# A change to a kernel

A Trainium2 kernel in raw Bass. Each change is traced through the code before it is run; then its result is given, and at the end why.

## The inputs

From the reference program:

~~~python
kernel_name = 'mk_gnn_resnorm_d2_gnn_r8_a479c0'
~~~

The reference program's inputs, by name, type and shape:

~~~text
x: float32 [1024, 768]
src: int32 [16384]
dst: int32 [16384]
L0_gnn_W1: float32 [768, 6144]
L0_gnn_a_src1: float32 [8, 768]
L0_gnn_a_dst1: float32 [8, 768]
L0_gnn_b1: float32 [6144]
L0_gnn_W2: float32 [6144, 768]
L0_gnn_a_src2: float32 [1, 768]
L0_gnn_a_dst2: float32 [1, 768]
L0_gnn_b2: float32 [768]
L1_gnn_W1: float32 [768, 768]
L1_gnn_b1: float32 [768]
L1_gnn_W2: float32 [768, 768]
L1_gnn_b2: float32 [768]
~~~

## The kernel

This version passes the check below. Parts that the changes do not touch are left out, as marked.

~~~python
import concourse.bass as bass
from concourse import mybir
from contextlib import ExitStack
F32 = mybir.dt.float32
F32R = mybir.dt.float32r
BF16 = mybir.dt.bfloat16
F16 = mybir.dt.float16
I16 = mybir.dt.int16
I32 = mybir.dt.int32
ALU = mybir.AluOpType
ACT = mybir.ActivationFunctionType
AX = mybir.AxisListType
P = 128
N = 1024
NB = N // P
D = 768
FB = D // P
HC = D // 2
H = 8
E = 16384
ET = E // P
HALF = N // 2
HNB = HALF // P
# ... lines 24 to 27 left out
NOT_LINKED = -1e30
# ... lines 29 to 31 left out
def split_products(nc, out, stationary, moving, first, last, grouped=True):
    (sh, sl), (mh, ml) = stationary, moving
    nc.tensor.matmul(out, sh, mh, start=first, stop=False, skip_group_check=not grouped)
    nc.tensor.matmul(out, sh, ml, start=False, stop=False, skip_group_check=not grouped)
    return nc.tensor.matmul(out, sl, mh, start=False, stop=last, skip_group_check=not grouped)
def gnn_resnorm(nc, x, src, dst, gat_w1, gat_a_src1, gat_a_dst1, gat_b1, gat_w2, gat_a_src2, gat_a_dst2, gat_b2,
# ... lines 38 to 40 left out
    def sem(name):
        held.append(nc.alloc_semaphore(name=f"{name}_{stage[0]}"))
        return held[-1]
# ... lines 44 to 48 left out
    with ctx:
        place = [SBUF_FROM]
        def sb(name, shape, dt, at=place):
            size = 2 if dt in (BF16, F16, I16) else 4
            for n in shape[1:]:
                size *= n
            t = nc.alloc_sbuf_tensor_at(name, shape, dt, offset=at[0])
            at[0] += -(-size // 32) * 32
            assert at[0] <= SBUF_TO, (name, at[0])
            return t
        countT = sb("countT", [P, NB, N], I16)
        ident = sb("ident", [P, P], F32)
        ones = sb("ones", [P, P], F32)
        zero_r = sb("zero_r", [P, P], F32R)
        src_logit = sb("src_logit", [P, H, NB], F32)
        src_logit02 = sb("src_logit02", [P, H, NB], F32)
        bias1 = sb("bias1", [P, H * FB], F32)
        dst_logit = sb("dst_logit", [P, H, NB], F32)
# ... lines 67 to 71 left out
        xh = sb("xh", [P, NB, D], F32R)
        xl = sb("xl", [P, NB, D], F32R)
        FREE_BESIDE_X = place[0]
        banks = [ctx.enter_context(nc.psum_tensor(f"bank{i}", [P, 512], F32)) for i in range(8)]
        logits_d = nc.dram_tensor("logits_scratch", [2 * H, N], F32, kind="Internal").ap()
        expo_d = nc.dram_tensor("expo_scratch", [2 * HNB, P], F32, kind="Internal").ap()
        logits2_d = nc.dram_tensor("logits2_scratch", [NB, P], F32, kind="Internal").ap()
        expo2_d = nc.dram_tensor("expo2_scratch", [2, NB, P], F32, kind="Internal").ap()
        dinv_d = nc.dram_tensor("dinv_scratch", [NB, P], F32, kind="Internal").ap()
        mask_d = nc.dram_tensor("mask_scratch", [P, NB * N], BF16, kind="Internal").ap()
        h2_d = nc.dram_tensor("h2_scratch", [N, D], F32, kind="Internal").ap()
        g_d = nc.dram_tensor("g_scratch", [N, D], F32, kind="Internal").ap()
        x1_d = nc.dram_tensor("x1_scratch", [N, D], F32, kind="Internal").ap()
# ... lines 85 to 87 left out
        hidden_to_rows(nc, ctx, sb, sem, FREE, banks, 1, locals())
        end_of_stage()
        x1 = second_attention(nc, ctx, sb, sem, FREE, banks, locals())
        graph_convolution(nc, ctx, sb, sem, banks, x1, locals())
def graph_and_logits(nc, sb, sem, FREE, banks, t):
    x, countT, ident, ones, zero_r, xh, xl = t["x"], t["countT"], t["ident"], t["ones"], t["zero_r"], t["xh"], t["xl"]
    src_logit, src_logit02, dst_logit, bias1 = t["src_logit"], t["src_logit02"], t["dst_logit"], t["bias1"]
    dinv, gcn_bias1, many_i, a2_cols = t["dinv"], t["gcn_bias1"], t["many_i"], t["a2_cols"]
    logits_d, dinv_d, mask_d, gat_w1 = t["logits_d"], t["dinv_d"], t["mask_d"], t["gat_w1"]
    at = [FREE]
# ... lines 98 to 110 stand in the diff
    edgeT = sb("edgeT", [P, 2, 2 * P], F32, at)
    quad_i = sb("quad_i", [P, P], I32, at)
    quad = sb("quad", [P, P], F32, at)
    quad_end = sb("quad_end", [P, P], F32, at)
    block_i = sb("block_i", [P, NB], I32, at)
    block_f = sb("block_f", [P, NB], F32, at)
    span = sb("span", [P, 2], F32, at)
    touch = sb("touch", [P, 2, NB], F32, at)
    touchT = sb("touchT", [P, 2, P], F32, at)
# ... lines 120 to 130 stand in the diff
    many = sb("many", [P, NB + 1], F32, at)
# ... lines 132 to 137 stand in the diff
    hot_free = [sem(f"hot_free{b}") for b in range(NB)]
    count_full, count_out, mask_done = sem("count_full"), sem("count_out"), sem("mask_done")
# ... lines 140 to 180 stand in the diff
        def _(pool):
            nc.gpsimd.memset(ident[:, :], 0.0).then_inc(const_g, 1)
            nc.gpsimd.iota(node_i[:, :], pattern=[[1, N]], base=0, channel_multiplier=0).then_inc(const_g, 1)
            nc.gpsimd.iota(quad_i[:, :], pattern=[[1, ET // 4], [0, 4]], base=0, channel_multiplier=0).then_inc(const_g, 1)
            nc.gpsimd.iota(block_i[:, :], pattern=[[P, NB]], base=0, channel_multiplier=0).then_inc(const_g, 1)
# ... lines 186 to 191 stand in the diff
            nc.vector.memset(ones[:, :], 1.0).then_inc(const_v, 1)
            dve.wait_ge(const_g, 5)
            nc.vector.tensor_copy(node_h[:, :], node_i[:, :]).then_inc(const_v, 1)
            nc.vector.tensor_copy(quad[:, :], quad_i[:, :]).then_inc(const_v, 1)
            nc.vector.tensor_copy(block_f[:, :], block_i[:, :]).then_inc(const_v, 1)
            dve.wait_ge(const_v, 5)
            nc.vector.tensor_scalar(quad_end[:, :], quad[:, :], -1.0, float(ET // 4), ALU.mult, ALU.add).then_inc(const_v, 1)
            nc.vector.tensor_scalar(zero_r[:, :], ones[:, :], 0.0, None, ALU.mult).then_inc(const_v, 1)
            dve.wait_ge(const_v, 7)
            nc.vector.tensor_scalar(quad[:, :], quad[:, :], 1.0, None, ALU.add).then_inc(const_v, 1)
# ... lines 202 to 210 left out
            nc.vector.tensor_tensor(touch[:, 0, :], touch[:, 0, :], touch[:, 1, :], ALU.mult).then_inc(span_done, 1)
# ... lines 212 to 216 left out
            nc.vector.tensor_tensor(touchT[0:NB, 0, :], banks[7][0:NB, 0:P], quad_end[0:NB, :], ALU.mult).then_inc(range_done, 1)
            nc.vector.tensor_tensor(touchT[0:NB, 1, :], banks[7][0:NB, 0:P], quad[0:NB, :], ALU.mult).then_inc(range_done, 1)
            dve.wait_ge(range_done, 2)
            nc.vector.tensor_reduce(range_f[0:NB, 0:1], touchT[0:NB, 0, :], AX.X, ALU.max).then_inc(range_done, 1)
            nc.vector.tensor_reduce(range_f[0:NB, 1:2], touchT[0:NB, 1, :], AX.X, ALU.max).then_inc(range_done, 1)
            dve.wait_ge(range_done, 4)
            nc.vector.tensor_scalar(range_f[0:NB, 0:1], range_f[0:NB, 0:1], 1.0, -1.0, ALU.max, ALU.mult).then_inc(range_done, 1)
            dve.wait_ge(range_done, 5)
            nc.vector.tensor_scalar(range_f[0:NB, 2:3], range_f[0:NB, 0:1], float(ET // 4), None, ALU.add).then_inc(range_done, 1)
            dve.wait_ge(range_done, 6)
            nc.vector.tensor_tensor(range_f[0:NB, 3:4], range_f[0:NB, 1:2], range_f[0:NB, 2:3], ALU.subtract).then_inc(range_done, 1)
            dve.wait_ge(range_done, 7)
            nc.vector.tensor_scalar(range_f[0:NB, 3:4], range_f[0:NB, 3:4], 1.0, None, ALU.max).then_inc(range_done, 1)
            dve.wait_ge(range_done, 8)
# ... lines 231 to 239 stand in the diff
                first_quad = dve.value_load(range_i[b:b + 1, 0:1], min_val=0, max_val=ET // 4 - 1)
                quads = dve.value_load(range_i[b:b + 1, 1:2], min_val=1, max_val=ET // 4)
                with dve.Fori(0, quads) as q:
                    for j in range(4):
                        tile = (q + first_quad) * 4 + j
                        dve.wait_ge(hot_free[b], q * 4 + (j + 1))
# ... lines 246 to 254 stand in the diff
            dve.wait_ge(deg_step, 2)
            nc.vector.tensor_scalar(many[:, 0:NB], deg[:, :], EXACT_COUNT, None, ALU.is_gt).then_inc(many_step, 1)
            dve.wait_ge(many_step, 1)
# ... lines 258 to 265 stand in the diff
            nc.vector.tensor_copy(logit[:, :, :], banks[6][:, 0:NB * 2 * H].rearrange("p (b r) -> p b r", b=NB)).then_inc(logit_done, 1)
            dve.wait_ge(logit_done, 1)
            by_head = logit[:, :, :].rearrange("p b (h k) -> p k h b", k=2)
            nc.vector.tensor_copy(src_logit[:, :, :], by_head[:, 0, :, :]).then_inc(logit_done, 1)
            nc.vector.tensor_scalar(src_logit02[:, :, :], by_head[:, 0, :, :], SLOPE, None, ALU.mult).then_inc(logit_done, 1)
            nc.vector.tensor_copy(dst_logit[:, :, :], by_head[:, 1, :, :]).then_inc(logit_done, 1)
        @block.scalar
        def _(act):
            def group_out(g):
                kind, n, i = g
                bank = banks[5 + group[g] % 3]
# ... lines 277 to 310 stand in the diff
            nc.scalar.copy(dinvT[:, :], banks[7][0:NB, 0:P]).then_inc(dinvT_done, 1)
            for i in range(2):
                act.wait_ge(logitT_full, i + 1)
                nc.scalar.copy(logitT[:, i * 512:(i + 1) * 512], banks[i][0:2 * H, :]).then_inc(logitT_done, 1)
        @block.tensor
        def _(pe):
            pe.wait_ge(const_g, 5)
            pe.wait_ge(edge_cast, 1)
            for i in range(2):
# ... lines 320 to 329 stand in the diff
            def turn(g):
                kind, n, i = g
                at = group[g]
                if at >= 3:
                    pe.wait_ge(turned_out, at - 2)
# ... lines 335 to 399 stand in the diff
                last.then_inc(logitT_full, 1)
            for b in range(NB):
                if b % 4 == 0:
                    pe.wait_ge(logitT_done, b // 4 + 1)
                last = nc.tensor.transpose(banks[6][:, b * 2 * H:(b + 1) * 2 * H], logitT[:, b * P:(b + 1) * P], ident[0:2 * H, 0:2 * H])
            last.then_inc(logit_full, 1)
STEPS = [("B", 0), ("B", 1)] + [s for k in range(2, FB) for s in (("C", k - 2), ("B", k))] + [("C", FB - 2), ("C", FB - 1)]
AT = {s: n for n, s in enumerate(STEPS)}
NS = len(STEPS)
RAW, PARTS = 3, 4
def attention_heads(nc, sb, sem, FREE, banks, t):
    countT, ident, ones, zero_r, xh, xl = t["countT"], t["ident"], t["ones"], t["zero_r"], t["xh"], t["xl"]
    src_logit, src_logit02, dst_logit, bias1 = t["src_logit"], t["src_logit02"], t["dst_logit"], t["bias1"]
    logits_d, expo_d, mask_d, h2_d = t["logits_d"], t["expo_d"], t["mask_d"], t["h2_d"]
    gat_w1, gat_w2 = t["gat_w1"], t["gat_w2"]
    at = [FREE]
# ... lines 416 to 422 left out
    wh = sb("wh", [P, PARTS, D], F32R, at)
    wl = sb("wl", [P, PARTS, D], F32R, at)
    wr = sb("wr", [P, RAW, D], F32, at)
# ... lines 426 to 435 left out
    mask = sb("mask_half", [P, HNB, N], BF16, at)
# ... lines 437 to 439 left out
    row_bc = nc.alloc_sbuf_tensor_at("row_bc", [P, N], F32, offset=e_at)
    yf = nc.alloc_sbuf_tensor_at("yf", [P, 2, HALF], F32, offset=e_at + 4 * N)
    junk = nc.alloc_sbuf_tensor_at("junk", [P, HNB, N], BF16, offset=r_at)
    rows = nc.alloc_sbuf_tensor_at("rows", [P, 2, D], F32, offset=r_at)
    cols = nc.alloc_sbuf_tensor_at("cols", [P, FB, HALF], F32, offset=h_at)
    U = 2 * H
    w_in = [sem(f"w_in{i}") for i in range(RAW)]
# ... lines 447 to 462 left out
    cols_done, rows_turned, rows_done, cols_saved = sem("cols_done"), sem("rows_turned"), sem("rows_done"), sem("cols_saved")
    rows_saved = [sem(f"rows_saved{i}") for i in range(2)]
    def units(engine, unit):
        with engine.Fori(0, H - 1) as h:
            unit(h, 0, h, (0, h + 1), False)
        unit(H - 1, 0, H - 1, (1, 0), False)
        unit(H, 1, 0, (1, 1), True)
        with engine.Fori(1, H - 1) as h:
            unit(h + H, 1, h, (1, h + 1), False)
        unit(U - 1, 1, H - 1, None, False)
    def work_bank(kind, k=0):
        at = {"sums": 0, "A": 1 + k + (k >= 3), "exponents": 4, "B": 8 + k}[kind]
        return banks[6 + at % 2]
    with nc.Block() as block:
        @block.sync
        def _(sp):
            def load_row(h):
                sp.dma_start(row_bc[:, :], logits_d[bass.ds(h * 2, 1), :].rearrange("a n -> (a n)").partition_broadcast(P)).then_inc(row_in, 16)
            def load_mask(half):
                sp.dma_start(mask[:, :, :].rearrange("p b n -> p (b n)"), mask_d[:, half * HNB * N:(half + 1) * HNB * N]).then_inc(mask_in, 16)
            def exponents_to_all(v):
# ... lines 484 to 486 left out
                sp.dma_start(expo_bc[:, :, :].rearrange("p k n -> p (k n)"), expo_d.rearrange("k p -> (k p)").partition_broadcast(P)).then_inc(expo_in, 16)
            def load_chunk(u, h, s):
                kind, k = STEPS[s]
                i = s % RAW
                sp.wait_ge(w_lo, u * NS + (s + 1))
                if kind == "B":
                    sp.dma_start(wr[:, i, :].rearrange("p (f c) -> p f c", f=FB),
                                 gat_w1[:, bass.ds(h * D + k * P, P)].rearrange("(f p) c -> p f c", p=P)).then_inc(w_in[i], 16)
                else:
                    sp.dma_start(wr[:, i, :], gat_w2[bass.ds(h * D + k * P, P), :]).then_inc(w_in[i], 16)
# ... lines 497 to 518 left out
        def _(pool):
            def sum_rows(v):
                for i in range(1, NB):
# ... lines 522 to 525 left out
                    nc.gpsimd.tensor_tensor(psum_rows[:, :], before, pf[:, i % 2, :], ALU.add).then_inc(p_sum, 1)
# ... lines 527 to 534 left out
        def _(act):
            def exponents_out(v):
                act.wait_ge(expoT_full, v + 1)
                nc.scalar.copy(expoT[:, :], work_bank("exponents")[0:2 * HNB, 0:P]).then_inc(expoT_out, 1)
# ... lines 539 to 542 left out
            def weight_high(v, i):
                act.wait_ge(p_full, v * NB + (i + 3))
                nc.scalar.copy(ph[:, i, :], pf[:, i % 2, :]).then_inc(p_hi, 1)
            def chunk_high(u, s):
                act.wait_ge(w_in[s % RAW], u * (NS // RAW * 16) + (s // RAW + 1) * 16)
                act.wait_ge(w_used, u * NS + (s + 1))
                nc.scalar.copy(wh[:, s % PARTS, :], wr[:, s % RAW, :]).then_inc(w_hi, 1)
            def unit(u, half, h, following, leaving):
                if leaving:
                    act.wait_ge(w_used, u * NS + PARTS)
                    for f in range(FB):
                        nc.scalar.copy(cols[:, f, :], banks[f][:, :]).then_inc(cols_done, 1)
                for f in range(FB):
# ... lines 556 to 558 left out
                    nc.scalar.copy(yh[:, f, :], yf[:, f % 2, :]).then_inc(y_hi, 1)
# ... lines 560 to 564 left out
                for s, (kind, k) in enumerate(STEPS):
                    if following and s < NB:
                        exponentials(u + 1, following[1], s)
                    if kind == "B":
# ... lines 569 to 573 left out
                        b = bias1[:, bass.ds(h * FB + k, 1)]
# ... lines 575 to 590 left out
        def _(dve):
            def exponents(v, half, h, ready=None):
                if ready:
                    ready()
                for c in range(HNB):
                    nc.vector.tensor_tensor_reduce(out=junk[:, c, :], in0=mask[:, c, :], in1=row_bc[:, :], scale=1.0, scalar=LOWEST,
                                                   op0=ALU.add, op1=ALU.max, accum_out=top[:, c:c + 1]).then_inc(top_sum, 1)
                dve.wait_ge(top_sum, v * HNB + HNB)
                ad = dst_logit[:, bass.ds(h, 1), half * HNB:(half + 1) * HNB].rearrange("p a c -> p (a c)")
                nc.vector.tensor_tensor(top[:, :], top[:, :], ad, ALU.add).then_inc(expo_step, 1)
                dve.wait_ge(expo_step, v * 4 + 1)
                nc.vector.scalar_tensor_tensor(out=top[:, :], in0=top[:, :], scalar=SLOPE, in1=top[:, :], op0=ALU.mult, op1=ALU.max).then_inc(expo_step, 1)
                dve.wait_ge(expo_step, v * 4 + 2)
                nc.vector.tensor_tensor(expo[:, 0, :], ad, top[:, :], ALU.subtract).then_inc(expo_step, 1)
                nc.vector.scalar_tensor_tensor(out=expo[:, 1, :], in0=ad, scalar=SLOPE, in1=top[:, :], op0=ALU.mult, op1=ALU.subtract).then_inc(expo_step, 1)
            def weight_products(v, half, i):
# ... lines 607 to 611 left out
                nc.vector.scalar_tensor_tensor(out=pf[:, i % 2, :], in0=e1[:, i % 2, :], scalar=1.0,
                                               in1=countT[:, i, half * HALF:(half + 1) * HALF], op0=ALU.min, op1=ALU.mult).then_inc(p_full, 1)
# ... lines 614 to 619 left out
            def unit(u, half, h, following, leaving):
                dve.wait_ge(den_full, u + 1)
                dve.wait_ge(y_out, u * FB + 1)
                nc.vector.tensor_scalar(rden[:, :], work_bank("sums")[:, :], DEN_EPS, None, ALU.add).then_inc(den_out, 1)
# ... lines 624 to 637 left out
                for f in range(FB + 1):
                    if f == 3 and leaving:
                        dve.wait_ge(top_sum, (u + 2) * HNB)
                        for b in range(HNB):
                            if b >= 2:
                                dve.wait_ge(rows_saved[b % 2], 16)
                            for i in range(2):
                                dve.wait_ge(rows_turned, 2 * b + i + 1)
                                nc.vector.tensor_copy(rows[:, b % 2, i * HC:(i + 1) * HC], banks[(2 * b + i) % FB][:, 0:HC]).then_inc(rows_done, 1)
                    if f < FB:
                        dve.wait_ge(y_full, u * FB + (f + 1))
                        dve.wait_ge(y_lo, u * FB + (f + 1))
                        nc.vector.tensor_tensor(yf[:, f % 2, :], work_bank("A", f)[:, :], rden[:, :], ALU.mult).then_inc(y_out, 1)
# ... lines 651 to 655 left out
                for s, (kind, k) in enumerate(STEPS):
                    if following and s < NB:
                        weight_products(u + 1, following[0], s)
                    if kind == "B":
                        dve.wait_ge(h_out, u * FB + (k + 3))
                        nc.vector.scalar_tensor_tensor(out=he[:, k % 2, :], in0=he[:, k % 2, :], scalar=1.0, in1=hr[:, k % 2, :],
                                                       op0=ALU.min, op1=ALU.add).then_inc(h_sum, 1)
# ... lines 663 to 688 left out
        def _(pe):
            def exponents_turned(v):
                pe.wait_ge(expo_step, v * 4 + 4)
                nc.tensor.transpose(work_bank("exponents")[0:2 * HNB, 0:P], expo[:, :, :].rearrange("p k c -> p (k c)"), ident[:, :]).then_inc(expoT_full, 1)
            def open_banks():
                for f in range(FB):
                    nc.tensor.matmul(banks[f][:, :], zero_r[:, :], xl[:, 0, 0:HALF], start=True, stop=False, skip_group_check=True)
            def close_banks():
                for f in range(FB):
                    last = nc.tensor.matmul(banks[f][:, :], zero_r[:, :], xl[:, 0, 0:HALF], start=False, stop=True, skip_group_check=True)
                return last
            def unit(u, half, h, following, leaving):
# ... lines 701 to 704 left out
                for f in range(FB):
                    if f == 1:
                        pe.wait_ge(den_out, u + 1)
                    elif f == 4 and following:
                        pe.wait_ge(expoT_out, u + 2)
                    elif f >= 2:
                        pe.wait_ge(y_out, u * FB + (f if f != 3 else f + 1))
                    fs = slice(f * P, (f + 1) * P)
                    for b in range(NB):
                        last = split_products(nc, work_bank("A", f)[:, :], (xh[:, b, fs], xl[:, b, fs]), (ph[:, b, :], pl[:, b, :]),
# ... lines 715 to 719 left out
                    if f == 2 and leaving:
                        pe.wait_ge(cols_done, FB)
                        for b in range(HNB):
                            for i in range(2):
# ... lines 724 to 726 left out
                                for j in range(3):
                                    last = nc.tensor.transpose(banks[n % FB][:, j * P:(j + 1) * P], cols[:, 3 * i + j, b * P:(b + 1) * P], ident[:, :])
# ... lines 729 to 732 left out
                for s, (kind, k) in enumerate(STEPS):
                    i = s % PARTS
                    pe.wait_ge(w_lo, u * NS + (s + 1 + RAW))
                    if kind == "B":
# ... lines 737 to 740 left out
                        for f in range(FB):
                            fs = slice(f * P, (f + 1) * P)
                            last = split_products(nc, work_bank("B", k)[:, :], (wh[:, i, fs], wl[:, i, fs]), (yh[:, f, :], yl[:, f, :]),
                                                  f == 0, f == FB - 1)
                    else:
                        pe.wait_ge(h_lo, u * FB + (k + 4))
                        for f in range(FB):
                            fs = slice(f * P, (f + 1) * P)
                            last = split_products(nc, banks[f][:, :], (wh[:, i, fs], wl[:, i, fs]), (hh[:, k % 3, :], hl[:, k % 3, :]),
# ... lines 750 to 758 left out
def hidden_to_rows(nc, ctx, sb, sem, FREE, banks, half, t):
    ident, h2_d = t["ident"], t["h2_d"]
    n = f"_{half}"
    at = [FREE]
    cols = sb("h2_cols" + n, [P, FB, HALF], F32, at)
    rows = sb("h2_rows" + n, [P, HNB, D], F32, at)
    cols_done, turned, rows_done, rows_out = (sem(s + n) for s in ("cols_done", "turned", "rows_done", "rows_out"))
    with nc.Block() as block:
        @block.scalar
        def _(act):
            for f in range(FB):
                nc.scalar.copy(cols[:, f, :], banks[f][:, :]).then_inc(cols_done, 1)
        @block.tensor
        def _(pe):
            pe.wait_ge(cols_done, FB)
            for b in range(HNB):
                pair = 2 * (b % 2)
                if b >= 2:
                    pe.wait_ge(rows_done, 2 * (b - 1))
                for i in range(2):
                    for j in range(3):
                        f = 3 * i + j
                        last = nc.tensor.transpose(banks[pair + i][:, j * P:(j + 1) * P], cols[:, f, b * P:(b + 1) * P], ident[:, :])
                    last.then_inc(turned, 1)
        @block.vector
        def _(dve):
            for b in range(HNB):
                for i in range(2):
                    dve.wait_ge(turned, 2 * b + i + 1)
                    nc.vector.tensor_copy(rows[:, b, i * HC:(i + 1) * HC], banks[2 * (b % 2) + i][:, 0:HC]).then_inc(rows_done, 1)
# ... lines 789 to 795 left out
def normalise(nc, dve, row, stats, moments, root, n, added, step, root_done):
    dve.wait_ge(added, 2 * n + 2)
    for i in range(2):
        nc.vector.bn_stats(stats[:, i, :], row[:, i * HC:(i + 1) * HC]).then_inc(step, 1)
# ... lines 800 to 802 left out
    nc.vector.tensor_scalar(root, moments[:, 1:2], LN_EPS, None, ALU.add).then_inc(step, 1)
    dve.wait_ge(root_done, n + 1)
    nc.vector.reciprocal(root, root).then_inc(step, 1)
    dve.wait_ge(step, NORM_STEPS * n + 5)
    nc.vector.tensor_scalar(row, row, moments[:, 0:1], root, ALU.subtract, ALU.mult).then_inc(step, 1)
def second_attention(nc, ctx, sb, sem, FREE, banks, t):
    x, countT, ident = t["x"], t["countT"], t["ident"]
    h2_d, mask_d, logits2_d, expo2_d = t["h2_d"], t["mask_d"], t["logits2_d"], t["expo2_d"]
    DX = D + 2
    at = [FREE]
    x1 = sb("x1", [P, NB, D], F32, at)
    b2_bc = sb("b2_bc", [P, D], F32, at)
    a2_bc = sb("a2_bc", [P, 2, D], F32, at)
    h2 = sb("h2", [P, 4, D], F32, at)
# ... lines 817 to 821 left out
    expo_bc = sb("expo2_bc", [P, 2, N], F32, at)
# ... lines 823 to 826 left out
    junk = [sb(f"junk2{i}", [P, N], BF16, at) for i in range(2)]
# ... lines 828 to 837 left out
    mask = nc.alloc_sbuf_tensor_at("mask2", [P, NB, N], BF16, offset=mask_at - 4 * NB * HALF * 4)
    in_sem = {k: sem("in2_" + k) for k in ("x", "b", "a", "mask", "row", "expo")}
    h2_in = [sem(f"h2_in{i}") for i in range(4)]
    logit_sum, g_hi, g_lo, g_one = sem("logit2_sum"), sem("g_hi"), sem("g_lo"), sem("g_one")
    xb_done, turned, turned_out, logits_out, small = (sem(n) for n in ("xb_done", "turned2", "turned2_out", "logits2_out", "small2"))
    top_sum, e_done, e_max, p_full, p_hi, p_lo = (sem(n) for n in ("top2_sum", "e2_done", "e2_max", "p2_full", "p2_hi", "p2_lo"))
    agg_full, bank_free, agg_step, norm_step, root_sem = (sem(n) for n in ("agg2_full", "agg2_free", "agg2_step", "norm1_step", "root1_done"))
    with nc.Block() as block:
        @block.sync
        def _(sp):
            for b in range(NB):
# ... lines 849 to 852 left out
                if b == 0:
                    sp.dma_start(a2_bc[:, 0, :], t["gat_a_src2"].rearrange("a c -> (a c)").partition_broadcast(P)).then_inc(in_sem["a"], 16)
                    sp.dma_start(a2_bc[:, 1, :], t["gat_a_dst2"].rearrange("a c -> (a c)").partition_broadcast(P)).then_inc(in_sem["a"], 16)
                if b == 3:
                    sp.dma_start(mask[:, :, :].rearrange("p b n -> p (b n)"), mask_d).then_inc(in_sem["mask"], 16)
                    sp.dma_start(x1[:, :, :], x.rearrange("(b p) f -> p b f", p=P)).then_inc(in_sem["x"], 16)
                    sp.dma_start(b2_bc[:, :], t["gat_b2"].partition_broadcast(P)).then_inc(in_sem["b"], 16)
            sp.wait_ge(turned_out, 1)
            sp.dma_start(logits2_d, logit2T[:, :]).then_inc(logits_out, 16)
            sp.wait_ge(logits_out, 16)
            sp.dma_start(row_bc[:, :], logits2_d.rearrange("b p -> (b p)").partition_broadcast(P)).then_inc(in_sem["row"], 16)
            sp.wait_ge(turned_out, 2)
            sp.dma_start(expo2_d.rearrange("k b p -> (k b) p"), expoT[:, :]).then_inc(logits_out, 16)
            sp.wait_ge(logits_out, 32)
            sp.dma_start(expo_bc[:, :, :].rearrange("p k n -> p (k n)"), expo2_d.rearrange("k b p -> (k b p)").partition_broadcast(P)).then_inc(in_sem["expo"], 16)
        @block.scalar
        def _(act):
            for b in range(NB):
                act.wait_ge(h2_in[b % 4], 16 * (b // 4 + 1))
                nc.scalar.copy(gh[:, b, 0:D], h2[:, b % 4, :]).then_inc(g_hi, 1)
            act.wait_ge(turned, 1)
            nc.scalar.copy(logit2T[:, :], banks[0][0:NB, 0:P]).then_inc(turned_out, 1)
            act.wait_ge(turned, 2)
            nc.scalar.copy(expoT[:, :], banks[1][0:2 * NB, 0:P]).then_inc(turned_out, 1)
            act.wait_ge(in_sem["expo"], 16)
            for half in range(2):
                for i in range(NB + 1):
# ... lines 880 to 886 left out
                    if i >= 1:
                        act.wait_ge(p_full, c)
                        nc.scalar.copy(ph[half][:, i - 1, :], pf[:, (i - 1) % 2, :]).then_inc(p_hi, 1)
# ... lines 890 to 893 left out
        def _(dve):
            nc.vector.tensor_scalar(gh[:, :, D:DX], ident[:, 0:2 * NB].rearrange("p (b c) -> p b c", c=2), 0.0, 1.0, ALU.mult, ALU.add).then_inc(g_one, 1)
            nc.vector.tensor_scalar(gl[:, :, D:DX], ident[:, 0:2 * NB].rearrange("p (b c) -> p b c", c=2), 0.0, None, ALU.mult).then_inc(g_one, 1)
            dve.wait_ge(in_sem["a"], 32)
            for b in range(NB):
                dve.wait_ge(h2_in[b % 4], 16 * (b // 4 + 1))
                for k in range(2):
                    if b >= 1:
                        dve.wait_ge(logit_sum, 2 * b + k - 1)
                    nc.vector.tensor_tensor_reduce(out=junk[k][:, 0:D], in0=h2[:, b % 4, :], in1=a2_bc[:, k, :], scale=1.0, scalar=0.0,
                                                   op0=ALU.mult, op1=ALU.add, accum_out=logit2[:, k, b:b + 1]).then_inc(logit_sum, 1)
                dve.wait_ge(g_hi, b + 1)
                nc.vector.tensor_tensor(gl[:, b, 0:D], h2[:, b % 4, :], gh[:, b, 0:D].bitcast(F32), ALU.subtract).then_inc(g_lo, 1)
            dve.wait_ge(logit_sum, 2 * NB)
            nc.vector.tensor_scalar(logit02[:, :], logit2[:, 0, :], SLOPE, None, ALU.mult).then_inc(small, 1)
            dve.wait_ge(in_sem["x"], 16)
            dve.wait_ge(in_sem["b"], 16)
            for b in range(NB):
                nc.vector.tensor_tensor(x1[:, b, :], x1[:, b, :], b2_bc[:, :], ALU.add).then_inc(xb_done, 1)
            dve.wait_ge(in_sem["row"], 16)
            dve.wait_ge(in_sem["mask"], 16)
            for b in range(NB):
                if b >= 2:
                    dve.wait_ge(top_sum, b - 1)
                nc.vector.tensor_tensor_reduce(out=junk[b % 2][:, :], in0=mask[:, b, :], in1=row_bc[:, :], scale=1.0, scalar=LOWEST,
                                               op0=ALU.add, op1=ALU.max, accum_out=top[:, b:b + 1]).then_inc(top_sum, 1)
            dve.wait_ge(top_sum, NB)
            nc.vector.tensor_tensor(top[:, :], top[:, :], logit2[:, 1, :], ALU.add).then_inc(small, 1)
            dve.wait_ge(small, 2)
            nc.vector.scalar_tensor_tensor(out=top[:, :], in0=top[:, :], scalar=SLOPE, in1=top[:, :], op0=ALU.mult, op1=ALU.max).then_inc(small, 1)
            dve.wait_ge(small, 3)
            nc.vector.tensor_tensor(expo[:, 0, :], logit2[:, 1, :], top[:, :], ALU.subtract).then_inc(small, 1)
            nc.vector.scalar_tensor_tensor(out=expo[:, 1, :], in0=logit2[:, 1, :], scalar=SLOPE, in1=top[:, :], op0=ALU.mult, op1=ALU.subtract).then_inc(small, 1)
            for half in range(2):
                for i in range(NB + 1):
                    c = half * NB + i
                    if i < NB:
# ... lines 931 to 935 left out
                        nc.vector.scalar_tensor_tensor(out=pf[:, i % 2, :], in0=e1[:, i % 2, :], scalar=1.0,
                                                       in1=countT[:, i, half * HALF:(half + 1) * HALF], op0=ALU.min, op1=ALU.mult).then_inc(p_full, 1)
# ... lines 938 to 940 left out
            for b in range(NB):
                left, right = banks[2 * (b % 4)], banks[2 * (b % 4) + 1]
                dve.wait_ge(agg_full, b + 1)
                nc.vector.tensor_scalar(rden[:, b:b + 1], right[:, HC:HC + 1], DEN_EPS, None, ALU.add).then_inc(agg_step, 1)
# ... lines 945 to 975 left out
def graph_convolution(nc, ctx, sb, sem, banks, x1, t):
    countT, ident, dinv, gcn_bias1 = t["countT"], t["ident"], t["dinv"], t["gcn_bias1"]
    dinv_d, g_d, x1_d, gcn_w1, gcn_w2, out = t["dinv_d"], t["g_d"], t["x1_d"], t["gcn_w1"], t["gcn_w2"], t["out"]
    at = [t["FREE"]]
# ... lines 980 to 983 left out
    xh = sb("gxh", [P, NB, D], F32R, at)
# ... lines 985 to 1006 left out
    w_in = [sem(f"gw_in{i}") for i in range(RAW)]
    w_hi, w_lo, w_used = sem("gw_hi"), sem("gw_lo"), sem("gw_used")
    x_f, x_hi, x_lo = sem("gx_f"), sem("gx_hi"), sem("gx_lo")
# ... lines 1010 to 1016 left out
    agg_full, added, norm_step, root_done, out_done = (sem(n) for n in ("gagg_full", "gadded", "gnorm_step", "groot_done", "gout_done"))
    CH = 2 * FB
    with nc.Block() as block:
# ... lines 1020 to 1185 left out
        def _(pe):
            pe.wait_ge(x_lo, NB)
            for half in range(2):
# ... lines 1189 to 1192 left out
                for f in range(FB):
# ... lines 1194 to 1197 left out
                    fs = slice(f * P, (f + 1) * P)
# ... lines 1199 to 1201 left out
                for k in range(FB):
# ... lines 1203 to 1210 left out
                    for f in range(FB):
                        fs = slice(f * P, (f + 1) * P)
# ... lines 1213 to 1262 left out
~~~

## The check

Each version is built for the chip and then run in the instruction-level simulator with its race detector on. The run must end, and the outputs must be finite and agree with the reference within bounds. A version can fail by a data race, a semaphore race, a deadlock, NaN or inf, wrong values, a read of memory that it has not written, or a refusal by the build. The simulator fills memory that was never written with NaN and refuses most reads of bytes that still belong to an earlier tile. The race detector takes semaphore waits and drains, with what follows from them, as order. Queue order serves between TensorE's matmuls and transposes, except in the row-tile case below; on another engine it does not order a compute instruction's write after an earlier compute instruction's read, whatever the distance. It also counts as data races, when nothing orders them, two engines on one PSUM bank and 32-partition quadrant, reads included; two matmuls from different row tiles of one tiling mode into one bank and quadrant; and two Pool instructions in which different Q7 cores both read or both write the same 16 partitions, the cores being counted from each operand's start partition. A wait on an engine's compute instruction covers its earlier compute instructions. Most reads of SBUF or PSUM bytes last written under another tensor's name are refused, padding included.

## Change 1, to the kernel above

~~~diff
--- before.py
+++ after.py
@@ -98,13 +98,16 @@
     xr = sb("pro_x", [P, NB, D], F32, at)
     xT = sb("pro_xT", [P, FB, N], F32, at)
     w = [sb(f"pro_w{i}", [P, FB, D], F32, at) for i in range(2)]
-    wT = sb("pro_wT", [P, 4, HC], F32, at)
+    a_bc = sb("a_bc", [P, 2, 2, D], F32, at)
+    product = sb("product", [P, 2, D], F32, at)
+    junk = sb("pro_junk", [P, 2, D], BF16, at)
     hot_src = [sb(f"hot_src{i}", [P, N], BF16, at) for i in range(4)]
     hot_dst = [sb(f"hot_dst{i}", [P, P], BF16, at) for i in range(4)]
     node_h = sb("node_h", [P, N], F16, at)
     node_i = nc.alloc_sbuf_tensor_at("node_i", [P, N], I32, offset=at[0])
+    logitT = nc.alloc_sbuf_tensor_at("logitT", [2 * H, N], F32, offset=at[0])
     count = [sb(f"count{i}", [P, N], F32, at) for i in range(2)]
-    mask = sb("mask", [P, NB, N], BF16, at)
+    mask = sb("mask", [P, 2, N], BF16, at)
     dinvT = nc.alloc_sbuf_tensor_at("dinvT", [NB, P], F32, offset=at[0])
     edge_i = sb("edge_i", [P, 2, P], I32, at)
     edge_f = sb("edge_f", [P, 2, P], F32, at)
@@ -120,11 +123,9 @@
     range_f = sb("range_f", [P, 4], F32, at)
     range_i = sb("range_i", [P, 2], I32, at)
     zero_b = sb("zero_b", [P, 512], BF16, at)
-    rows_in = sb("rows_in", [H * FB, 3, P], F32, at)
-    a_cols = sb("a_cols", [P, H * FB, 2], F32, at)
+    rows_in = sb("rows_in", [H * FB, P], F32, at)
     small_in = sb("small_in", [FB, 3, P], F32, at)
     v = sb("v", [P, FB, 2 * H], F32, at)
-    logitT = sb("logitT", [2 * H, N], F32, at)
     logit = sb("logit", [P, NB, 2 * H], F32, at)
     deg_parts = sb("deg_parts", [P, NB, 2], F32, at)
     deg = sb("deg", [P, NB], F32, at)
@@ -132,6 +133,8 @@
     edges_in, small_rows_in = sem("edges_in"), sem("small_rows_in")
     x_in = sem("x_in")
     w_in = [sem(f"w_in{i}") for i in range(2)]
+    a_in = [sem(f"a_in{i}") for i in range(2)]
+    product_full, product_sum, v_sum = sem("product_full"), sem("product_sum"), sem("v_sum")
     const_g, const_v, edge_cast, edgeT_full, edgeT_done = (sem(n) for n in ("const_g", "const_v", "edge_cast", "edgeT_full", "edgeT_done"))
     span_done, span_full, range_done = sem("span_done"), sem("span_full"), sem("range_done")
     hot_ready = [sem(f"hot_ready{b}") for b in range(NB)]
@@ -140,41 +143,42 @@
     turned, turned_out = sem("turned"), sem("turned_out")
     x_hi, x_lo = sem("x_hi"), sem("x_lo")
     cols_full, cols_done = sem("cols_full"), sem("cols_done")
-    head_done, v_full, v_done = sem("head_done"), sem("v_full"), sem("v_done")
     logitT_full, logitT_done, logit_full, logit_done, logits_out = (sem(n) for n in ("logitT_full", "logitT_done", "logit_full", "logit_done", "logits_out"))
-    deg_step, root_done, dinv_done, dinvT_full, dinvT_done, dinv_out, mask_out = (sem(n) for n in ("deg_step", "root_done", "dinv_done", "dinvT_full", "dinvT_done", "dinv_out", "mask_out"))
+    deg_step, root_done, dinv_done, dinvT_full, dinvT_done, dinv_out = (sem(n) for n in ("deg_step", "root_done", "dinv_done", "dinvT_full", "dinvT_done", "dinv_out"))
+    mask_out = [sem(f"mask_out{i}") for i in range(2)]
     many_step, many_full, many_done = sem("many_step"), sem("many_full"), sem("many_done")
-    XG, CG, WG = 2 * FB, 2, 2 * FB
-    order = [("x", g, 0) for g in range(XG)]
-    for b in range(NB + 1):
-        if b >= 1:
-            order += [("count", b - 1, i) for i in range(CG)]
-        if b < NB:
-            order += [("w", b, q) for q in range(WG)]
-    group = {g: n for n, g in enumerate(order)}
+    XG, CG = 2 * FB, 2
+    order = [[("x", g, 0) for g in range(2 * b, min(2 * b + 2, XG))] + [("count", b, i) for i in range(CG)] for b in range(NB)]
+    group = {g: n for n, g in enumerate(g for of_block in order for g in of_block)}
+    BY_VECTOR = 2
     with nc.Block() as block:
         @block.sync
         def _(sp):
             sp.dma_start(edge_i[:, 0, :], t["src"].rearrange("(t p) -> t p", p=P)).then_inc(edges_in, 16)
             sp.dma_start(edge_i[:, 1, :], t["dst"].rearrange("(t p) -> t p", p=P)).then_inc(edges_in, 16)
             sp.dma_start(xr[:, :, :], x.rearrange("(b p) f -> p b f", p=P)).then_inc(x_in, 16)
-            for i, name in enumerate(("gat_a_src1", "gat_a_dst1")):
-                sp.dma_start(rows_in[:, i, :], t[name].rearrange("h (k p) -> (h k) p", p=P)).then_inc(small_rows_in, 16)
-            sp.dma_start(rows_in[:, 2, :], t["gat_b1"].rearrange("(k p) -> k p", p=P)).then_inc(small_rows_in, 16)
+            sp.dma_start(rows_in[:, :], t["gat_b1"].rearrange("(k p) -> k p", p=P)).then_inc(small_rows_in, 16)
             for i, name in enumerate(("gat_a_src2", "gat_a_dst2")):
                 sp.dma_start(small_in[:, i, :], t[name].rearrange("a (k p) -> (a k) p", p=P)).then_inc(small_rows_in, 16)
             sp.dma_start(small_in[:, 2, :], t["gcn_b1"].rearrange("(k p) -> k p", p=P)).then_inc(small_rows_in, 16)
-            for h in range(H):
-                if h >= 2:
-                    sp.wait_ge(head_done, h - 1)
-                sp.dma_start(w[h % 2][:, :, :], gat_w1[:, h * D:(h + 1) * D].rearrange("(f p) c -> p f c", p=P)).then_inc(w_in[h % 2], 16)
-            sp.wait_ge(mask_done, NB)
-            sp.dma_start(mask_d, mask[:, :, :].rearrange("p b n -> p (b n)")).then_inc(mask_out, 16)
+            for h in range(NB + 1):
+                if h < H:
+                    if h >= 2:
+                        sp.wait_ge(v_sum, (h - 1) * 2 * BY_VECTOR)
+                        sp.wait_ge(product_sum, (h - 1) * 2 * (FB - BY_VECTOR))
+                    for k, name in enumerate(("gat_a_src1", "gat_a_dst1")):
+                        sp.dma_start(a_bc[:, h % 2, k, :], t[name][h, :].partition_broadcast(P)).then_inc(a_in[h % 2], 16)
+                    sp.dma_start(w[h % 2][:, :, :], gat_w1[:, h * D:(h + 1) * D].rearrange("(f p) c -> p f c", p=P)).then_inc(w_in[h % 2], 16)
+                if h >= 1:
+                    b = h - 1
+                    sp.wait_ge(mask_done, b + 1)
+                    sp.dma_start(mask_d[:, b * N:(b + 1) * N], mask[:, b % 2, :]).then_inc(mask_out[b % 2], 16)
             sp.wait_ge(dinvT_done, 1)
             sp.dma_start(dinv_d, dinvT[:, :]).then_inc(dinv_out, 16)
             sp.wait_ge(logitT_done, 2)
             sp.dma_start(logits_d, logitT[:, :]).then_inc(logits_out, 16)
-            sp.wait_ge(mask_out, 16)
+            for i in range(2):
+                sp.wait_ge(mask_out[i], 16 * NB // 2)
             sp.wait_ge(dinv_out, 16)
             sp.wait_ge(logits_out, 16)
         @block.gpsimd
@@ -186,6 +190,16 @@
             pool.wait_ge(const_g, 4)
             nc.gpsimd.affine_select(out=ident[:, :], in_=ident[:, :], compare_op=ALU.not_equal, fill=1.0, base=0,
                                     pattern=[[-1, P]], channel_multiplier=1).then_inc(const_g, 1)
+            n = 0
+            for h in range(H):
+                pool.wait_ge(w_in[h % 2], 16 * (h // 2 + 1))
+                pool.wait_ge(a_in[h % 2], 32 * (h // 2 + 1))
+                for f in range(BY_VECTOR, FB):
+                    for k in range(2):
+                        if n >= 2:
+                            pool.wait_ge(product_sum, n - 1)
+                        nc.gpsimd.tensor_tensor(product[:, n % 2, :], w[h % 2][:, f, :], a_bc[:, h % 2, k, :], ALU.mult).then_inc(product_full, 1)
+                        n += 1
         @block.vector
         def _(dve):
             nc.vector.memset(zero_b[:, :], 0.0).then_inc(const_v, 1)
@@ -231,9 +245,20 @@
             nc.vector.tensor_copy(range_i[0:NB, :], range_f[0:NB, 2:4]).then_inc(range_done, 1)
             dve.wait_ge(range_done, 9)
             dve.wait_ge(edgeT_done, 2)
-            def mask_of(b):
+            def beside_block(b):
+                dve.wait_ge(w_in[b % 2], 16 * (b // 2 + 1))
+                dve.wait_ge(a_in[b % 2], 32 * (b // 2 + 1))
+                for f in range(BY_VECTOR):
+                    for k in range(2):
+                        n = 2 * (b * BY_VECTOR + f) + k
+                        if n >= 2:
+                            dve.wait_ge(v_sum, n - 1)
+                        nc.vector.tensor_tensor_reduce(out=junk[:, k, :], in0=w[b % 2][:, f, :], in1=a_bc[:, b % 2, k, :], scale=1.0, scalar=0.0,
+                                                       op0=ALU.mult, op1=ALU.add, accum_out=v[:, f, 2 * b + k:2 * b + k + 1]).then_inc(v_sum, 1)
                 dve.wait_ge(count_out, 2 * b + 2)
-                nc.vector.tensor_scalar(mask[:, b, :], count[b % 2][:, :], 0.0, NOT_LINKED, ALU.is_equal, ALU.mult).then_inc(mask_done, 1)
+                if b >= 2:
+                    dve.wait_ge(mask_out[b % 2], 16 * (b // 2))
+                nc.vector.tensor_scalar(mask[:, b % 2, :], count[b % 2][:, :], 0.0, NOT_LINKED, ALU.is_equal, ALU.mult).then_inc(mask_done, 1)
                 dve.wait_ge(x_hi, b + 1)
                 nc.vector.tensor_tensor(xl[:, b, :], xr[:, b, :], xh[:, b, :].bitcast(F32), ALU.subtract).then_inc(x_lo, 1)
             for b in range(NB):
@@ -246,9 +271,7 @@
                         nc.vector.tensor_scalar(hot_src[j][:, :], node_h[:, :], edgeT[:, 0, bass.ds(tile, 1)], None, ALU.is_equal)
                         nc.vector.tensor_scalar(hot_dst[j][:, :], node_h[:, b * P:(b + 1) * P], edgeT[:, 1, bass.ds(tile, 1)], None,
                                                 ALU.is_equal).then_inc(hot_ready[b], 1)
-                if b >= 1:
-                    mask_of(b - 1)
-            mask_of(NB - 1)
+                beside_block(b)
             nc.vector.tensor_tensor(deg[:, :], deg_parts[:, :, 0], deg_parts[:, :, 1], ALU.add).then_inc(deg_step, 1)
             dve.wait_ge(deg_step, 1)
             nc.vector.tensor_scalar(deg[:, :], deg[:, :], 1.0, None, ALU.add).then_inc(deg_step, 1)
@@ -258,8 +281,6 @@
             nc.vector.tensor_reduce(many[:, NB:NB + 1], many[:, 0:NB], AX.X, ALU.add).then_inc(many_step, 1)
             dve.wait_ge(root_done, 1)
             nc.vector.reciprocal(dinv[:, :], deg[:, :]).then_inc(dinv_done, 1)
-            dve.wait_ge(v_full, 1)
-            nc.vector.tensor_copy(v[:, :, :], banks[4][:, 0:FB * 2 * H].rearrange("p (f r) -> p f r", f=FB)).then_inc(v_done, 1)
             dve.wait_ge(many_full, 1)
             nc.vector.tensor_copy(many_i[0:1, 0:1], banks[5][0:1, 0:1]).then_inc(many_done, 1)
             dve.wait_ge(logit_full, 1)
@@ -277,34 +298,34 @@
                 act.wait_ge(turned, group[g] + 1)
                 if kind == "x":
                     to, frm = xT[:, n // 2, (n % 2) * 512:(n % 2 + 1) * 512], bank[:, :]
-                elif kind == "count":
+                else:
                     to, frm = countT[:, 4 * i:4 * i + 4, n * P:(n + 1) * P], bank[:, :].rearrange("p (s d) -> p s d", s=4)
-                else:
-                    to, frm = wT[:, i % 4, :], bank[:, 0:HC]
                 nc.scalar.copy(to, frm).then_inc(turned_out, 1)
+            def sum_products(h, fs):
+                for f in fs:
+                    for k in range(2):
+                        n = 2 * (h * (FB - BY_VECTOR) + f - BY_VECTOR) + k
+                        act.wait_ge(product_full, n + 1)
+                        nc.scalar.activation(product[:, n % 2, :], product[:, n % 2, :], ACT.Copy,
+                                             accum_out=v[:, f, 2 * h + k:2 * h + k + 1]).then_inc(product_sum, 1)
             act.wait_ge(cols_full, 1)
-            nc.scalar.copy(a_cols[:, :, :], banks[4][:, 0:2 * H * FB].rearrange("p (k c) -> p c k", k=2)).then_inc(cols_done, 1)
-            nc.scalar.copy(bias1[:, :], banks[4][:, 2 * H * FB:3 * H * FB]).then_inc(cols_done, 1)
+            nc.scalar.copy(bias1[:, :], banks[4][:, 0:H * FB]).then_inc(cols_done, 1)
             nc.scalar.copy(a2_cols[:, :, :], banks[4][:, 256:256 + 2 * FB].rearrange("p (k c) -> p c k", k=2)).then_inc(cols_done, 1)
             nc.scalar.copy(gcn_bias1[:, :], banks[4][:, 256 + 2 * FB:256 + 3 * FB]).then_inc(cols_done, 1)
-            for g in range(XG):
-                group_out(("x", g, 0))
-            for b in range(NB + 1):
-                if b < NB:
-                    act.wait_ge(count_full, b + 1)
-                    if b >= 2:
-                        act.wait_ge(turned, group[("count", b - 2, 1)] + 1)
-                        act.wait_ge(mask_done, b - 1)
-                    for i in range(2):
-                        nc.scalar.activation(count[b % 2][:, i * 512:(i + 1) * 512], banks[2 * (b % 2) + i][:, :], ACT.Copy,
-                                             accum_out=deg_parts[:, b, i:i + 1]).then_inc(count_out, 1)
-                    nc.scalar.copy(xh[:, b, :], xr[:, b, :]).then_inc(x_hi, 1)
-                if b >= 1:
-                    for i in range(CG):
-                        group_out(("count", b - 1, i))
-                if b < NB:
-                    for q in range(WG):
-                        group_out(("w", b, q))
+            act.wait_ge(x_in, 16)
+            for b in range(NB):
+                nc.scalar.copy(xh[:, b, :], xr[:, b, :]).then_inc(x_hi, 1)
+                sum_products(b, range(BY_VECTOR, BY_VECTOR + 2))
+                act.wait_ge(count_full, b + 1)
+                if b >= 2:
+                    act.wait_ge(turned, group[("count", b - 2, 1)] + 1)
+                    act.wait_ge(mask_done, b - 1)
+                for i in range(2):
+                    nc.scalar.activation(count[b % 2][:, i * 512:(i + 1) * 512], banks[2 * (b % 2) + i][:, :], ACT.Copy,
+                                         accum_out=deg_parts[:, b, i:i + 1]).then_inc(count_out, 1)
+                for g in order[b]:
+                    group_out(g)
+                sum_products(b, range(BY_VECTOR + 2, FB))
             act.wait_ge(many_step, 2)
             nc.scalar.activation(deg[:, :], deg[:, :], ACT.Sqrt).then_inc(root_done, 1)
             act.wait_ge(dinvT_full, 1)
@@ -320,10 +341,9 @@
                 nc.tensor.transpose(banks[5 + i][:, 0:P], edge_f[:, i, :], ident[:, :]).then_inc(edgeT_full, 1)
             pe.wait_ge(span_done, 5)
             nc.tensor.transpose(banks[7][0:NB, 0:P], touch[:, 0, :], ident[:, :]).then_inc(span_full, 1)
-            pe.wait_ge(small_rows_in, 96)
+            pe.wait_ge(small_rows_in, 64)
             K = H * FB
-            for i in range(3):
-                nc.tensor.transpose(banks[4][:, i * K:(i + 1) * K], rows_in[:, i, :], ident[0:K, 0:K])
+            nc.tensor.transpose(banks[4][:, 0:K], rows_in[:, :], ident[0:K, 0:K])
             for i in range(3):
                 last = nc.tensor.transpose(banks[4][:, 256 + i * FB:256 + (i + 1) * FB], small_in[:, i, :], ident[0:FB, 0:FB])
             last.then_inc(cols_full, 1)
@@ -335,65 +355,41 @@
                 bank = banks[5 + at % 3]
                 if kind == "x":
                     parts = [xr[:, 4 * (n % 2) + j, (n // 2) * P:(n // 2 + 1) * P] for j in range(4)]
-                elif kind == "count":
+                else:
                     parts = [count[n % 2][:, (4 * i + j) * P:(4 * i + j + 1) * P] for j in range(4)]
-                else:
-                    c = i // 2
-                    parts = [w[n % 2][:, 3 * (i % 2) + j, c * P:(c + 1) * P] for j in range(3)]
                 for j, part in enumerate(parts):
                     last = nc.tensor.transpose(bank[:, j * P:(j + 1) * P], part, ident[:, :])
                 last.then_inc(turned, 1)
-            def weigh(h, q):
-                c = q // 2
-                pe.wait_ge(turned_out, group[("w", h, q)] + 1)
-                for j in range(3):
-                    f = 3 * (q % 2) + j
-                    last = nc.tensor.matmul(banks[4][:, f * 2 * H + 2 * h:f * 2 * H + 2 * h + 2], wT[:, q % 4, j * P:(j + 1) * P],
-                                            a_cols[:, h * FB + c, :], start=False, stop=False, skip_group_check=True)
-                return last
             pe.wait_ge(x_in, 16)
             pe.wait_ge(range_done, 9)
-            for g in range(XG):
-                turn(("x", g, 0))
-            pe.wait_ge(cols_done, 4)
-            nc.tensor.matmul(banks[4][:, :], zero_b[:, 0:P], zero_b[:, :], start=True, stop=False, skip_group_check=True)
-            for b in range(NB + 1):
-                if b < NB:
-                    quads = pe.value_load(range_i[b:b + 1, 1:2], min_val=1, max_val=ET // 4)
-                    pair = banks[2 * (b % 2)], banks[2 * (b % 2) + 1]
-                    if b >= 2:
-                        pe.wait_ge(count_out, 2 * (b - 1))
-                    for i in range(2):
-                        last = nc.tensor.matmul(pair[i][:, :], zero_b[:, 0:P], zero_b[:, :], start=True, stop=False, skip_group_check=True)
-                    last.then_inc(hot_free[b], 4)
-                    with pe.Fori(0, quads) as q:
-                        for j in range(4):
-                            pe.wait_ge(hot_ready[b], q * 4 + (j + 1))
-                            for i in range(2):
-                                last = nc.tensor.matmul(pair[i][:, :], hot_dst[j][:, :], hot_src[j][:, i * 512:(i + 1) * 512],
-                                                        start=False, stop=False, skip_group_check=True)
-                            last.then_inc(hot_free[b], 1)
-                    for i in range(2):
-                        last = nc.tensor.matmul(pair[i][:, :], zero_b[:, 0:P], zero_b[:, :], start=False, stop=True, skip_group_check=True)
-                    last.then_inc(count_full, 1)
-                if b >= 1:
-                    pe.wait_ge(count_out, 2 * b)
-                    for i in range(CG):
-                        turn(("count", b - 1, i))
-                if b < NB:
-                    pe.wait_ge(w_in[b % 2], 16 * (b // 2 + 1))
-                    for q in range(WG + 2):
-                        if q < WG:
-                            turn(("w", b, q))
-                        if q >= 2:
-                            last = weigh(b, q - 2)
-                    last.then_inc(head_done, 1)
-            nc.tensor.matmul(banks[4][:, :], zero_b[:, 0:P], zero_b[:, :], start=False, stop=True, skip_group_check=True).then_inc(v_full, 1)
-            pe.wait_ge(turned_out, len(order))
+            for b in range(NB):
+                quads = pe.value_load(range_i[b:b + 1, 1:2], min_val=1, max_val=ET // 4)
+                pair = banks[2 * (b % 2)], banks[2 * (b % 2) + 1]
+                if b >= 2:
+                    pe.wait_ge(count_out, 2 * (b - 1))
+                for i in range(2):
+                    last = nc.tensor.matmul(pair[i][:, :], zero_b[:, 0:P], zero_b[:, :], start=True, stop=False, skip_group_check=True)
+                last.then_inc(hot_free[b], 4)
+                with pe.Fori(0, quads) as q:
+                    for j in range(4):
+                        pe.wait_ge(hot_ready[b], q * 4 + (j + 1))
+                        for i in range(2):
+                            last = nc.tensor.matmul(pair[i][:, :], hot_dst[j][:, :], hot_src[j][:, i * 512:(i + 1) * 512],
+                                                    start=False, stop=False, skip_group_check=True)
+                        last.then_inc(hot_free[b], 1)
+                for i in range(2):
+                    last = nc.tensor.matmul(pair[i][:, :], zero_b[:, 0:P], zero_b[:, :], start=False, stop=True, skip_group_check=True)
+                last.then_inc(count_full, 1)
+                for g in order[b]:
+                    if g == ("count", b, 0):
+                        pe.wait_ge(count_out, 2 * b + 2)
+                    turn(g)
+            pe.wait_ge(turned_out, len(group))
             pe.wait_ge(dinv_done, 1)
             nc.tensor.transpose(banks[7][0:NB, 0:P], dinv[:, :], ident[:, :]).then_inc(dinvT_full, 1)
             nc.tensor.matmul(banks[5][0:1, 0:1], many[:, NB:NB + 1], ones[:, 0:1], start=True, stop=True).then_inc(many_full, 1)
-            pe.wait_ge(v_done, 1)
+            pe.wait_ge(v_sum, 2 * H * BY_VECTOR)
+            pe.wait_ge(product_sum, 2 * H * (FB - BY_VECTOR))
             for i in range(2):
                 for f in range(FB):
                     last = nc.tensor.matmul(banks[i][0:2 * H, :], v[:, f, :], xT[:, f, i * 512:(i + 1) * 512], start=(f == 0), stop=(f == FB - 1))
~~~

### Trace

1. Hunks in order.
- Allocations: `wT` goes. `a_bc` [P,2,2,D] F32, `product` [P,2,D] F32 and `junk` [P,2,D] BF16 come. `logitT` is placed over `count[0]`, and `mask` shrinks to two slots.
- `rows_in` loses two planes; `a_cols` and the old `logitT` go.
- Semaphores: `a_in[2]`, `product_full`, `product_sum`, `v_sum` and `mask_out[2]` are new; `head_done`, `v_full` and `v_done` go. `order` becomes one list per block.
- SP: the loads and the per-block mask stores share one loop.
- Pool: new products for f = 2..5.
- DVE: `beside_block` does the f = 0,1 sums, the mask and `xl`; the `v` copy from bank 4 goes.
- ACT: `sum_products`, and a new loop order.
- PE: the weight turns, `weigh` and the bank-4 accumulation go; the turns are regrouped.

2. Space. Added: a_bc 12288 + product 6144 + junk 3072 = 21504 bytes. Removed: wT 6144, mask 12288, rows_in 1024, a_cols 384, logitT 4096 = 23936. The stage shrinks by 2432 bytes.

3. `logitT` over `count[0]`. It is [16, 1024] F32, 4096 bytes per partition, exactly the width of `count[0]`, which `node_i` also covers. `node_i` is consumed by the `node_h` cast before any hot matrix, so before `count_full`. `count[0]` is last used at b = 6, by the DVE mask and the PE turns. ACT writes `logitT` after `logitT_full`. PE issues those matmuls after `pe.wait_ge(dinv_done, 1)`, which DVE reaches after mask 7, and PE's own turns come earlier. The two ACT copies fill both 512-column halves before `logitT_done` 2, and each transpose group waits for its half. Nobody reads `count` afterwards. No stale name is read.

4. Small rows. DMAs on `small_rows_in`: gat_b1, two second-layer rows and gcn_b1, which is 4 × 16 = 64, matching `pe.wait_ge(small_rows_in, 64)`. `banks[4][:, 0:K]` gets 48 columns; ACT reads `0:H * FB` = 48 into `bias1`. The others stay at 256. Does dropping `cols_done, 4` expose bank 4? The matmuls into bank 4 that it guarded are removed, and no PE line after the transposes writes it in this stage.

5. SP loads. Heads 0 and 1 load freely. At h = 2, the waits are `v_sum` ≥ 4 and `product_sum` ≥ 8: head 0 gives 2·2 on DVE and 4·2 on ACT. At h = 7: 24 and 48, heads 0..5. So w[1] and a_bc[1], last used by head 5, are free. Do these waits cover the Pool reads? `product_sum` comes from an ACT instruction behind `product_full`, which is the Pool completion, so yes.
`a_in[h % 2]` gains 32 per head, and readers wait for 32·(h//2+1): the full sum of both DMAs. Head 2's increments are issued only after both readers of head 0 passed their waits. `w_in` follows the same pattern with 16. The Trainium skill's DMA page warns that increments of two DMAs in flight on one semaphore can mix; here only the full total is used, so the mix cannot pass a wait early.

6. Pool and ACT products. Pool's n runs 0..63. ACT's n = 2·(4h + f − 2) + k: h 0, f 2, k 0 gives 0; h 3, f 4, k 1 gives 29; h 7, f 5, k 1 gives 63. Pool visits the same (h, f, k) in the same order. Slot reuse: Pool n waits `product_sum` ≥ n − 1, so product n − 2 is consumed. ACT n waits `product_full` ≥ n + 1. Operands are SBUF F32, so Pool touches no PSUM. All start at partition 0, so each Q7 core keeps its own 16 partitions. The ACT output is in place, element for element; `accum_out` goes to a distinct fp32 column, the form already used for `deg_parts`.

7. DVE sums. n = 2·(2b + f) + k goes 0..31. `junk[:, k, :]` with k = n % 2 is reused after `v_sum` ≥ n − 1, so write after write is ordered. `v` columns: DVE owns f = 0,1 and ACT f = 2..5, with 2h + k ≤ 15. All 96 columns are written. PE waits for `v_sum` 32 and `product_sum` 64, the exact totals. The value is Σ over c of W[f·128+p, h·D+c]·a[h,c], which is what the removed matmuls formed; column order (h k) matches `by_head`. The bf16 `junk` is a discarded output; the accumulator lands in F32.

8. Mask slots. DVE at b = 2 waits `mask_out[0]` ≥ 16, at b = 7 `mask_out[1]` ≥ 48 (blocks 1, 3, 5). SP stores block b after `mask_done` ≥ b + 1 to columns b·N.., the old layout. Store b + 2 is issued after DVE passed its wait on store b, so increments do not overlap. The end waits 16·8//2 = 64 per slot, four stores each.

9. Turn groups. Blocks 0..5 hold x, x, count, count; blocks 6 and 7 hold two counts: 24 + 4 = 28 = `len(group)`. Block 0 takes 0..3, block 1 4..7, block 6 24, 25, block 7 26, 27. PE and ACT walk the same lists. Bank reuse waits `turned_out` ≥ at − 2: group 4 needs 2 and group 5 needs 3, both in block 0, so PE is not held before ACT's block 1. Group 7 needs 5, and ACT can give group 4 once past block 1's counts. Banks 5..7 held edgeT and span results; the first turn now follows block 0's loop, whose `hot_ready` DVE gives after `dve.wait_ge(edgeT_done, 2)` and `range_done` 9.

10. Count buffers. ACT at b = 2 waits for turn index 3 + 1 = 4 and `mask_done` ≥ 1, so both readers of `count[0]` are done. PE waits `count_out` ≥ 2b + 2 before turning the counts and 2(b − 1) before reopening a pair. Banks 0,1 for the logits: PE passed `count_out` 16 in block 7.

11. Is there a cycle? ACT block b first needs products of head b, so w_b. SP loads w_b after head b − 2 is finished and, from its previous turn, after `mask_done` ≥ b − 1, i.e. block b − 2. Block b − 2's mask needs only ACT's counts of b − 2 and `mask_out` of b − 4. Head b − 2's second half comes after ACT's turns of that block. For b = 2: SP at h = 1 waits mask 0, at h = 2 head 0; neither needs ACT block 2. DVE block b + 1 needs PE's opening matmul, after PE's block b turns, which need only ACT. At h = 8 no load is made and mask 7 goes out. Every edge points to earlier work.

12. `xh` and `xl`. ACT copies `xr` after `act.wait_ge(x_in, 16)`; DVE reads after `x_hi` ≥ b + 1, which carries that wait. `xT` is complete at `turned_out` 28 before the logit matmuls. The `many` and `dinv` transposes use banks 5 and 7 after the same wait.

13. Weighing. No fault was found. The riskiest new access is the DMA reload of `w[h % 2]` and `a_bc` under readers on Pool and DVE; `sp.wait_ge(v_sum, (h - 1) * 2 * BY_VECTOR)` with `sp.wait_ge(product_sum, (h - 1) * 2 * (FB - BY_VECTOR))` closes it. The new ordering of SP masks and loads is acyclic by step 11. The forecast is that the version passes.

Verdict before the run: it passes the check (chance of passing: 90 in 100).

### Result

The version passed the check.

## Why change 1 passed

A near version was refused by the build:

~~~text
AssertionError: SBUF tensor logitT_101 at offset=226112 size=4096 overflows SBUF (230208 > 229376)
  line 1255, in kernel: gnn_resnorm(nc, *args, out)
  line 85, in gnn_resnorm: graph_and_logits(nc, sb, sem, FREE_BESIDE_X, banks, locals())
  line 128, in graph_and_logits: logitT = sb("logitT", [2 * H, N], F32, at)
  line 55, in sb: t = nc.alloc_sbuf_tensor_at(name, shape, dt, offset=at[0])
~~~

From that version to this one:

~~~diff
--- before.py
+++ after.py
@@ -106,4 +106,5 @@
     node_h = sb("node_h", [P, N], F16, at)
     node_i = nc.alloc_sbuf_tensor_at("node_i", [P, N], I32, offset=at[0])
+    logitT = nc.alloc_sbuf_tensor_at("logitT", [2 * H, N], F32, offset=at[0])
     count = [sb(f"count{i}", [P, N], F32, at) for i in range(2)]
     mask = sb("mask", [P, 2, N], BF16, at)
@@ -126,5 +127,4 @@
     small_in = sb("small_in", [FB, 3, P], F32, at)
     v = sb("v", [P, FB, 2 * H], F32, at)
-    logitT = sb("logitT", [2 * H, N], F32, at)
     logit = sb("logit", [P, NB, 2 * H], F32, at)
     deg_parts = sb("deg_parts", [P, NB, 2], F32, at)
@@ -149,5 +149,5 @@
     many_step, many_full, many_done = sem("many_step"), sem("many_full"), sem("many_done")
     XG, CG = 2 * FB, 2
-    order = [[("count", b, i) for i in range(CG)] + [("x", g, 0) for g in range(2 * b, min(2 * b + 2, XG))] for b in range(NB)]
+    order = [[("x", g, 0) for g in range(2 * b, min(2 * b + 2, XG))] + [("count", b, i) for i in range(CG)] for b in range(NB)]
     group = {g: n for n, g in enumerate(g for of_block in order for g in of_block)}
     BY_VECTOR = 2
@@ -381,6 +381,7 @@
                     last = nc.tensor.matmul(pair[i][:, :], zero_b[:, 0:P], zero_b[:, :], start=False, stop=True, skip_group_check=True)
                 last.then_inc(count_full, 1)
-                pe.wait_ge(count_out, 2 * b + 2)
                 for g in order[b]:
+                    if g == ("count", b, 0):
+                        pe.wait_ge(count_out, 2 * b + 2)
                     turn(g)
             pe.wait_ge(turned_out, len(group))
~~~

The tightest place is SBUF. The near version kept `logitT = sb("logitT", [2 * H, N], F32, at)` as its own 4096 bytes. The build refused it: offset 226112 plus 4096 is 230208, which is 832 bytes over 229376. That limit comes from the message and equals the Trainium skill's 224 KiB per partition. The passing version places `logitT` with `alloc_sbuf_tensor_at(..., offset=at[0])` just before `count`, so it shares the 4096 bytes of `count[0]`.

The alias could break if `logitT` were written while `count[0]` was still read, or if a stale name were read. Its last readers, at block 6, are the DVE mask and the PE turns. DVE signals `dinv_done` after all masks. PE issues its turns, then passes `pe.wait_ge(dinv_done, 1)`, then runs the matmuls that raise `logitT_full`. ACT writes `logitT` only after that, and a wait on an engine's compute instruction covers its earlier compute instructions (the check's rule). Both 512-column halves are written before SP stores them, and PE waits for each half it transposes.

The near version also had another group order and another place for the `count_out` wait. Its message is about space alone and shows nothing about these.

The trace in hindsight. The forecast was right. Steps 2 and 3 decided it: a net change of −2432 bytes, which counts the 4096 of `logitT` as removed, and the ordered reuse of `count[0]`. Without that overlay the same sum is +1664.

Step 11 is false in "needs only ACT's counts of b − 2 and `mask_out` of b − 4": `beside_block` first waits on `w_in`, `a_in` and `v_sum`. Those point to earlier loads and to DVE's own earlier sums, so the order stays acyclic. Step 12 is false in "The `many` and `dinv` transposes": `many` goes through a matmul into bank 5.

The pass settles the doubts about deadlock, slot reuse and `logitT` for the simulator only; a chip run is not run.

To carry over. When new buffers are paid for by placing one tensor over another, add up the space with and without the overlay, then trace the old tensor's last reader on each engine to the wait before the new tensor's first write.
